# A change to a kernel

A Trainium2 kernel in raw Bass. Each change is traced through the code before it is run; then its result is given, and at the end why.

## The inputs

From the reference program:

~~~python
kernel_name = 'mk_vit_tower_d1_tok_img1024_r4_315dd4'
~~~

The reference program's inputs, by name, type and shape:

~~~text
x: float32 [32, 64, 64, 3]
L0_tok_weight: float32 [256, 768]
L0_attn_Wq: float32 [256, 1024]
L0_attn_Wk: float32 [256, 1024]
L0_attn_Wv: float32 [256, 1024]
L0_attn_Wo: float32 [1024, 256]
L0_attn_bo: float32 [256]
L0_ffn_gate_w: float32 [256, 8]
L0_ffn_gate_b: float32 [8]
L0_ffn_w1: float32 [8, 256, 512]
L0_ffn_b1: float32 [8, 512]
L0_ffn_w2: float32 [8, 256, 512]
L0_ffn_b2: float32 [8, 512]
L0_ffn_wg: float32 [8, 512, 512]
L0_ffn_bg: float32 [8, 512]
L0_ffn_w3: float32 [8, 512, 256]
L0_ffn_b3: float32 [8, 256]
~~~

## The kernel

This version passes the check below. Parts that the changes do not touch are left out, as marked.

~~~python
import concourse.bass as bass
from concourse import mybir
from contextlib import ExitStack
def vit_block_kernel(
    nc: bass.Bass,
    patches: bass.AP,
    tok_w: bass.AP,
    wq: bass.AP,
    wk: bass.AP,
    wv: bass.AP,
    wo: bass.AP,
    bo: bass.AP,
    gate_w: bass.AP,
    gate_b: bass.AP,
    expert_w: bass.AP,
    b3: bass.AP,
    slot_rows: bass.AP,
    out: bass.AP,
    ffn: int,
):
    f32 = mybir.dt.float32
    f32r = mybir.dt.float32r
# ... lines 23 to 25 left out
    ALU = mybir.AluOpType
    ACT = mybir.ActivationFunctionType
    AX = mybir.AxisListType
    P = 128
    TT, _, DC, _ = patches.shape
    TOK = TT * P
    H = tok_w.shape[1]
    HC = H // P
    INNER = wq.shape[1]
    DH = 64
    HEADS = INNER // DH
    IC = INNER // P
    SEQ = 16
    QUAD = 32
    NQ = P // QUAD
    E = gate_w.shape[1]
    TOPK = 2
    FC = ffn // P
    F = ffn
    EW = expert_w.shape[2]
# ... lines 46 to 49 left out
    O_BG = O_W3 + FC * H
    OVER = (TOK * TOPK - 1) // P
    BLOCKS = E + OVER
    ITERS = BLOCKS + 1
    EXTRA = ITERS + 2 - E
    SCALE = 1.0 / ((1.0 / H ** 0.5) * (DC * P) ** 0.5)
    EPS = 1e-5
    BETA = 1.0 / DH ** 0.5
    MASKED = -3.0e38
    CONSTS = 21
    ctx = ExitStack()
    with ctx:
        def sb(name, shape, dt=f32):
            return ctx.enter_context(nc.sbuf_tensor(name, shape, dt))
        def sem(name):
            return ctx.enter_context(nc.semaphore(name))
# ... lines 66 to 80 left out
        gw_sb = sb("gw_sb", [P, HC, E])
# ... lines 82 to 86 left out
        mv = sb("mv", [P, TT, 2])
        vare = sb("vare", [P, TT])
        halved = sb("halved", [P, TT])
        newton = sb("newton", [P, TT, 8])
        rough = sb("rough", [P, TT], i32)
        rstd = sb("rstd", [P, TT])
        nT = sb("nT", [P, HC, TOK])
# ... lines 94 to 100 left out
        lg = sb("lg", [P, TT, E])
# ... lines 102 to 136 left out
        onehot = sb("onehot", [P, TT, 2 * P], f32r)
        eps_c = sb("eps_c", [P, 1])
        zrow = sb("zrow", [P, H])
        xT = sb("xT", [P, HC, 2 * P])
        wv_raw = qT[:, 0:HC * INNER // TOK].rearrange("p a n -> p (a n)").rearrange("p (c n) -> p c n", c=HC)
        wq_raw, wk_raw = (oT[:, a * HC * INNER // TOK:(a + 1) * HC * INNER // TOK].rearrange("p a n -> p (a n)").rearrange("p (c n) -> p c n", c=HC)
                          for a in range(2))
        with nc.sbuf_tensor("wq_parts", [P, 2, HC, INNER], f32r) as wq_parts, \
                nc.sbuf_tensor("wk_parts", [P, 2, HC, INNER], f32r) as wk_parts, \
                nc.sbuf_tensor("nT_parts", [P, 2, HC, TOK], f32r) as nT_parts:
            pass
        ew = sb("ew", [P, 2, EW])
        psA = ctx.enter_context(nc.psum_tensor("psA", [P, 2, 512], f32))
        psB = ctx.enter_context(nc.psum_tensor("psB", [P, 2, 512], f32))
        psC = ctx.enter_context(nc.psum_tensor("psC", [P, 4, 512], f32))
        p_x1, p_x2, p_gat, p_g, p_y = psA[:, 0, :], psA[:, 1, :], psB[:, 0, :], psB[:, 1, :], psC[:, 0, 0:H]
        x_loaded = [sem(f"x_loaded{t}") for t in range(TT)]
        tw_loaded, wv_loaded, wq_loaded, wk_loaded, wo_loaded, small_loaded = (
            sem(n) for n in ("tw_loaded", "wv_loaded", "wq_loaded", "wk_loaded", "wo_loaded", "small_loaded"))
        w12_loaded, wg_loaded, w3_loaded = ([sem(f"{n}{i}") for i in range(2)] for n in ("w12_loaded", "wg_loaded", "w3_loaded"))
        const_ready = sem("const_ready")
        tok_done, h_ready, stats_done, var_ready, newton_ready, rstd_ready, nrm_ready, nTp_done, nT_ready, nTh_ready, nTl_ready = (
            sem(n) for n in ("tok_done", "h_ready", "stats_done", "var_ready", "newton_ready", "rstd_ready", "nrm_ready", "nTp_done", "nT_ready", "nTh_ready", "nTl_ready"))
        v_done, v_evac, q_done, q_evac, k_done, k_evac = (
            sem(n) for n in ("v_done", "v_evac", "q_done", "q_evac", "k_done", "k_evac"))
        sc_done, sc_evac, mx_ready, sub_ready, exp_ready, rs_ready, rr_ready, p_ready, pT_ready = (
            sem(n) for n in ("sc_done", "sc_evac", "mx_ready", "sub_ready", "exp_ready", "rs_ready", "rr_ready", "p_ready", "pT_ready"))
        pv_done, o_ready, oTp_done, oT_ready, wo_done, hb_ready = (
            sem(n) for n in ("pv_done", "o_ready", "oTp_done", "oT_ready", "wo_done", "hb_ready"))
        lg_done, lg_ready, m8_ready, ix_ready, pick_ready, both_ready, absent_ready, cum_done, route, table_ready, slots_ready = (
            sem(n) for n in ("lg_done", "lg_ready", "m8_ready", "ix_ready", "pick_ready", "both_ready", "absent_ready", "cum_done", "route", "table_ready", "slots_ready"))
        prob_step, gth_ready = sem("prob_step"), sem("gth_ready")
        wvh_ready, wvl_ready, wqh_ready, wql_ready, wkh_ready, wkl_ready = (
            sem(n) for n in ("wvh_ready", "wvl_ready", "wqh_ready", "wql_ready", "wkh_ready", "wkl_ready"))
        h1_ready, ixf_ready = sem("h1_ready"), sem("ixf_ready")
        rel_ready, hot_part, hot_ready, gat_done, xT_ready, up2_done, up_done, x2_ready, z_ready = (
            sem(n) for n in ("rel_ready", "hot_part", "hot_ready", "gat_done", "xT_ready", "up2_done", "up_done", "x2_ready", "z_ready"))
        g_done, s_ready, y_done, y_ready, rank_ready, nh_ready, nl_ready = (
            sem(n) for n in ("g_done", "s_ready", "y_done", "y_ready", "rank_ready", "nh_ready", "nl_ready"))
        y_stored = [sem(f"y_stored{i}") for i in range(2)]
        ysel_loaded = [sem(f"ysel_loaded{i}") for i in range(TT)]
        rows_zeroed = sem("rows_zeroed")
        rel_renewed = sem("rel_renewed")
        mix_ready, out_ready, out_stored = sem("mix_ready"), sem("out_ready"), sem("out_stored")
        block = ctx.enter_context(nc.Block())
        PARTS = ((0, 0), (1, 0), (0, 1))
        def half(weights, a):
            return weights[:, :, a * INNER // 2:(a + 1) * INNER // 2]
        def fixed(b):
            return isinstance(b, int)
        def at_least(engine, signal, count):
            if not fixed(count) or count >= 1:
                engine.wait_ge(signal, count)
        def guarded(engine, n_blocks, block_no, stage, *args):
            if fixed(block_no) and block_no < E:
                if block_no >= 0:
                    stage(block_no, *args)
            else:
                with engine.If(n_blocks > block_no):
                    stage(block_no, *args)
        @block.sync
        def _(sp):
# ... lines 199 to 205 left out
            def expert(b):
                return b if fixed(b) else sp.value_load(etabi[0:1, bass.ds(b, 1)], min_val=0, max_val=E - 1)
            def load(e, par, lo, hi, signal):
                sp.dma_start(ew[:, par, lo:hi], expert_w[bass.ds(e, 1), :, lo:hi].rearrange("e p n -> (e p) n")
                             ).then_inc(signal[par], 16)
            def load_w12(b, par):
                load(expert(b), par, 0, O_WG, w12_loaded)
            def load_wg(b, par):
                load(expert(b), par, O_WG, O_W3, wg_loaded)
            def load_w3(b, par):
                e = expert(b)
                load(e, par, O_W3, EW, w3_loaded)
                sp.dma_start(b3_sb[:, par], b3[bass.ds(e, 1), :].rearrange("e h -> (e h)").partition_broadcast(P)
                             ).then_inc(w3_loaded[par], 16)
            sp.wait_ge(q_done, IC)
            sp.wait_ge(k_done, IC)
            sp.wait_ge(v_done, TT)
            for b in range(2):
# ... lines 224 to 226 left out
            def next_w12(b, par):
                sp.wait_ge(up_done, b - 1)
                load_w12(b, par)
            def next_wg(b, par):
                sp.wait_ge(g_done, b - 1)
                load_wg(b, par)
            def next_w3(b, par):
                sp.wait_ge(y_ready, b - 1)
                load_w3(b, par)
            def store_y(b, par):
                sp.wait_ge(y_ready, b + 1)
                sp.dma_start(slot_rows[bass.ds(b * P, P), :], ysb[:, par]).then_inc(y_stored[par], 16)
            sp.wait_ge(rows_zeroed, 16)
            def turn(k, par, n_blocks=None):
                guarded(sp, n_blocks, k + 2, next_w12, par)
                if not fixed(k) or k >= 1:
                    guarded(sp, n_blocks, k + 1, next_wg, 1 - par)
                guarded(sp, n_blocks, k - 2, store_y, par)
                if not fixed(k) or k >= 2:
                    guarded(sp, n_blocks, k, next_w3, par)
# ... lines 247 to 259 left out
        def _(pool):
# ... lines 261 to 264 left out
            nc.gpsimd.memset(zero8[:], 0.0).then_inc(const_ready, 1)
            nc.gpsimd.iota(iotai[:], pattern=[[1, P]], base=0, channel_multiplier=0).then_inc(const_ready, 1)
            nc.gpsimd.iota(prowi[:], pattern=[[0, 1]], base=0, channel_multiplier=1).then_inc(const_ready, 1)
            nc.gpsimd.memset(eps_c[:], EPS).then_inc(const_ready, 1)
            nc.gpsimd.memset(zrow[:], 0.0).then_inc(const_ready, 1)
            pool.wait_ge(const_ready, 9)
# ... lines 271 to 280 left out
            for q in range(NQ):
                m = mask[q * QUAD:(q + 1) * QUAD, 0:SEQ]
                pool.wait_ge(const_ready, 15 + q)
                nc.gpsimd.affine_select(out=m, in_=m, compare_op=ALU.is_gt, fill=MASKED, base=SEQ,
                                        pattern=[[0, SEQ]], channel_multiplier=-1).then_inc(const_ready, 1)
            pool.wait_ge(const_ready, 19)
# ... lines 287 to 296 left out
            def stored(b):
                pool.wait_ge(y_stored[b % 2], 16 * (b // 2 + 1))
# ... lines 299 to 308 left out
        def _(act):
            act.dma_start(bo_sb[:], bo.partition_broadcast(P)).then_inc(small_loaded, 16)
            act.dma_start(gw_sb[:], gate_w.rearrange("(c p) e -> p c e", p=P)).then_inc(small_loaded, 16)
            act.dma_start(gb_sb[:], gate_b.partition_broadcast(P)).then_inc(small_loaded, 16)
            act.wait_ge(const_ready, CONSTS)
            act.dma_start(slot_rows[E * P:BLOCKS * P, :].rearrange("(b p) h -> p b h", p=P),
                          zrow[:].rearrange("p (a h) -> p a h", a=1).broadcast_to([P, OVER, H])).then_inc(rows_zeroed, 16)
            def transposed_out(n, bank):
                act.wait_ge(nTp_done, n + 1)
                t = n % TT
                nc.scalar.activation(nT[:, :, t * P:(t + 1) * P], bank[:, t % 2, 0:HC * P].rearrange("p (c n) -> p c n", c=HC),
                                     ACT.Copy).then_inc(nT_ready, 1)
            def weights_high(raw, parts, a, loaded, signal):
                act.wait_ge(loaded, 16)
                nc.scalar.activation(half(parts[:, 0], a), half(raw, a), ACT.Copy).then_inc(signal, 1)
            def transposed_high(t):
                act.wait_ge(nTp_done, t + 1)
                nc.scalar.activation(nT_parts[:, 0, :, t * P:(t + 1) * P], psB[:, t % 2, 0:HC * P].rearrange("p (c n) -> p c n", c=HC),
                                     ACT.Copy).then_inc(nTh_ready, 1)
            for t in range(TT):
                act.wait_ge(tok_done, t + 1)
                nc.scalar.activation(hbuf[:, t], psA[:, t % 2, 0:H], ACT.Copy, scale=SCALE).then_inc(h_ready, 1)
                if t == 2:
                    weights_high(wv_raw, wv_parts, 0, wv_loaded, wvh_ready)
                    weights_high(wv_raw, wv_parts, 1, wv_loaded, wvh_ready)
            transposed_high(0)
            transposed_high(1)
            weights_high(wq_raw, wq_parts, 0, wq_loaded, wqh_ready)
            transposed_high(2)
            weights_high(wk_raw, wk_parts, 0, wk_loaded, wkh_ready)
            transposed_high(3)
            weights_high(wq_raw, wq_parts, 1, wq_loaded, wqh_ready)
            weights_high(wk_raw, wk_parts, 1, wk_loaded, wkh_ready)
            for c in range(IC):
                act.wait_ge(q_done, c + 1)
                nc.scalar.activation(qT[:, c], psC[:, 2 - 2 * (c % 2), :], ACT.Copy, scale=BETA).then_inc(q_evac, 1)
            def exponentials(t):
                act.wait_ge(sub_ready, t + 1)
                nc.scalar.activation(sc[:, t], sc[:, t], ACT.Exp).then_inc(exp_ready, 1)
            def heads_out(t):
                act.wait_ge(pv_done, t + 1)
                at_least(act, oTp_done, t - 1)
                nc.scalar.activation(o_tok[:, t % 2, 0:512], psC[:, 2, :], ACT.Copy).then_inc(o_ready, 1)
            def heads_transposed(t):
                act.wait_ge(oTp_done, t + 1)
                nc.scalar.activation(oT[:, 0:4, t * P:(t + 1) * P], psB[:, 0, :].rearrange("p (c n) -> p c n", c=4), ACT.Copy
                                     ).then_inc(oT_ready, 1)
            def values_out(t, bank):
                act.wait_ge(v_done, t + 1)
                nc.scalar.activation(v_sb[:, t], psC[:, bank:bank + 2, :].rearrange("p a n -> p (a n)"), ACT.Copy
                                     ).then_inc(v_evac, 1)
            values_out(1, 2)
# ... lines 361 to 378 left out
            def x_out(b):
                act.wait_ge(gat_done, b // 2 + 1)
                nc.scalar.activation(xT[:].rearrange("p c n -> p (c n)"), p_gat, ACT.Copy).then_inc(xT_ready, 1)
            def x2_out(b, par):
                act.wait_ge(up2_done, b + 1)
                act.wait_ge(wg_loaded[par], 8 * (b - par) + 16)
                at_least(act, z_ready, b)
                for c in range(FC):
                    nc.scalar.activation(x2s[:, c], p_x2[:, c * P:(c + 1) * P], ACT.Identity, bias=ew[:, par, O_B2 + c:O_B2 + c + 1]
                                         ).then_inc(x2_ready, 1)
            def silu(b, par):
                act.wait_ge(g_done, b + 1)
                act.wait_ge(w3_loaded[par], 16 * (b - par) + 32)
                at_least(act, y_done, b - 1)
                for c in range(FC):
                    nc.scalar.activation(sT[:, par, c], p_g[:, c * P:(c + 1) * P], ACT.Silu, bias=ew[:, par, O_BG + c:O_BG + c + 1]
                                         ).then_inc(s_ready, 1)
            def turn(k, par, n_blocks=None):
                guarded(act, n_blocks, k, x2_out, par)
                if par == 1:
                    guarded(act, n_blocks, k + 1, x_out)
                guarded(act, n_blocks, k - 1, silu, 1 - par)
            x_out(0)
            for k in range(4):
                turn(k, k % 2)
            act.wait_ge(prob_step, 1)
            nc.scalar.activation(gth[:], gdiff[:], ACT.Tanh, scale=0.5).then_inc(gth_ready, 1)
            act.wait_ge(table_ready, 1)
            n_blocks = act.value_load(nbi[0:1, 0:1], min_val=E, max_val=BLOCKS)
            with act.Fori(2, ITERS // 2) as i:
                for par in range(2):
                    turn(2 * i + par, par, n_blocks)
        @block.vector
        def _(dve):
            def layer_norm(n, source_ready, source_count):
                t = n % TT
                dve.wait_ge(source_ready, source_count)
                nc.vector.bn_stats(stats[:, t], hbuf[:, t]).then_inc(stats_done, 1)
                dve.wait_ge(stats_done, n + 1)
                nc.vector.bn_aggr(mv[:, t], stats[:, t]).then_inc(var_ready, 1)
            def layer_norm_end(n):
                t = n % TT
                v, half, r0 = vare[:, t:t + 1], halved[:, t:t + 1], rough[:, t:t + 1]
                base = 9 * n
                def step(i, instruction):
                    instruction.then_inc(newton_ready, 1)
                    dve.wait_ge(newton_ready, base + i)
                dve.wait_ge(var_ready, n + 1)
                step(1, nc.vector.tensor_scalar(v, mv[:, t, 1:2], EPS, None, ALU.add))
                step(2, nc.vector.tensor_scalar(r0, vare[:, t:t + 1].bitcast(i32), 1, None, ALU.logical_shift_right))
                step(3, nc.vector.tensor_scalar(r0, r0, -1.0, float(0x5f3759df), ALU.mult, ALU.add))
                step(4, nc.vector.tensor_scalar(half, v, -0.5, None, ALU.mult))
                guess = rough[:, t:t + 1].bitcast(f32)
                for a in range(3):
                    square = newton[:, t, 2 * a:2 * a + 1]
                    better = newton[:, t, 2 * a + 1:2 * a + 2] if a < 2 else rstd[:, t:t + 1]
                    step(5 + 2 * a, nc.vector.scalar_tensor_tensor(square, guess, half, guess, ALU.mult, ALU.mult))
                    improved = nc.vector.scalar_tensor_tensor(better, square, 1.5, guess, ALU.add, ALU.mult)
                    if a < 2:
                        step(6 + 2 * a, improved)
                    else:
                        improved.then_inc(rstd_ready, 1)
                    guess = better
                dve.wait_ge(rstd_ready, n + 1)
                nc.vector.tensor_scalar(nrm[:, t], hbuf[:, t], mv[:, t, 0:1], rstd[:, t:t + 1], ALU.subtract, ALU.mult
                                        ).then_inc(nrm_ready, 1)
            def values_out(t):
                dve.wait_ge(v_done, t + 1)
                nc.vector.tensor_copy(v_sb[:, t], psC[:, 2 * (t % 2):2 * (t % 2) + 2, :].rearrange("p a n -> p (a n)")
                                      ).then_inc(v_evac, 1)
            def transposed_low(t):
                dve.wait_ge(nTh_ready, t + 1)
                at = slice(t * P, (t + 1) * P)
                nc.vector.tensor_tensor(nT_parts[:, 1, :, at], psB[:, t % 2, 0:HC * P].rearrange("p (c n) -> p c n", c=HC),
                                        nT_parts[:, 0, :, at].bitcast(f32), ALU.subtract).then_inc(nTl_ready, 1)
            def wq_low(a):
                dve.wait_ge(wqh_ready, a + 1)
                nc.vector.tensor_tensor(half(wq_parts[:, 1], a), half(wq_raw, a), half(wq_parts[:, 0], a).bitcast(f32), ALU.subtract
                                        ).then_inc(wql_ready, 1)
            for t in range(TT):
                layer_norm(t, h_ready, t + 1)
                layer_norm_end(t)
            transposed_low(0)
            transposed_low(1)
            transposed_low(2)
            wq_low(0)
            transposed_low(3)
            wq_low(1)
            values_out(0)
            dve.wait_ge(small_loaded, 48)
            for t in range(TT):
                nc.vector.tensor_tensor(hbuf[:, t], hbuf[:, t], bo_sb[:], ALU.add).then_inc(hb_ready, 1)
            dve.wait_ge(const_ready, CONSTS)
            nc.vector.tensor_scalar(sbase[:], iota[:, 0:E], float(P), None, ALU.mult).then_inc(route, 1)
            for c in range(IC):
                dve.wait_ge(k_done, c + 1)
                nc.vector.tensor_copy(kT[:, c], psC[:, 3 - 2 * (c % 2), :]).then_inc(k_evac, 1)
            def scores_out(t):
                dve.wait_ge(sc_done, 1)
                nc.vector.tensor_tensor(sc[:, t].rearrange("p (u c) k -> p u c k", u=2),
                                        (psA, psB)[t // 2][:, :, t % 2 * IC * QUAD:(t % 2 + 1) * IC * QUAD].rearrange("p u (c k) -> p u c k", c=IC),
                                        mask[:].rearrange("p (a b k) -> p a b k", a=1, b=1).broadcast_to([P, 2, IC, QUAD]),
                                        ALU.add).then_inc(sc_evac, 1)
            def shift(t):
                dve.wait_ge(sc_evac, t + 1)
                nc.vector.tensor_reduce(mx[:, t], sc[:, t], AX.X, ALU.max).then_inc(mx_ready, 1)
                dve.wait_ge(mx_ready, t + 1)
                nc.vector.tensor_tensor(sc[:, t], sc[:, t], mx[:, t].rearrange("p (h a) -> p h a", a=1).broadcast_to([P, HEADS, QUAD]),
                                        ALU.subtract).then_inc(sub_ready, 1)
            def probabilities(t):
                dve.wait_ge(exp_ready, t + 1)
                nc.vector.tensor_reduce(rs[:, t], sc[:, t], AX.X, ALU.add).then_inc(rs_ready, 1)
                dve.wait_ge(rs_ready, t + 1)
                nc.vector.reciprocal(rr[:, t], rs[:, t]).then_inc(rr_ready, 1)
                dve.wait_ge(rr_ready, t + 1)
                nc.vector.tensor_tensor(sc[:, t], sc[:, t], rr[:, t].rearrange("p (h a) -> p h a", a=1).broadcast_to([P, HEADS, QUAD]),
                                        ALU.mult).then_inc(p_ready, 1)
                dve.wait_ge(p_ready, t + 1)
                at_least(dve, pv_done, t - 1)
                nc.vector.transpose(pT[:, t % 2].rearrange("p h k -> p (h k)"), sc[:, t].rearrange("p h k -> p (h k)")
                                    ).then_inc(pT_ready, 1)
            def heads_out(t):
                dve.wait_ge(pv_done, t + 1)
                at_least(dve, oTp_done, t - 1)
                nc.vector.tensor_copy(o_tok[:, t % 2, 512:1024], psC[:, 3, :]).then_inc(o_ready, 1)
            def heads_transposed(t):
                dve.wait_ge(oTp_done, t + 1)
                nc.vector.tensor_copy(oT[:, 4:8, t * P:(t + 1) * P], psB[:, 1, :].rearrange("p (c n) -> p c n", c=4)
                                      ).then_inc(oT_ready, 1)
            def hidden_out(t):
                dve.wait_ge(wo_done, t + 1)
                if t == 0:
                    dve.wait_ge(hb_ready, TT)
                nc.vector.tensor_tensor(hbuf[:, t], psC[:, t % 2, 0:H], hbuf[:, t], ALU.add).then_inc(h1_ready, 1)
                layer_norm(TT + t, h1_ready, t + 1)
            def norm_parts(t):
                dve.wait_ge(nrm_ready, TT + t + 1)
                nc.vector.tensor_copy(nrm_parts[:, 0, t], nrm[:, t]).then_inc(nh_ready, 1)
                dve.wait_ge(nh_ready, t + 1)
                nc.vector.tensor_tensor(nrm_parts[:, 1, t], nrm[:, t], nrm_parts[:, 0, t].bitcast(f32), ALU.subtract
                                        ).then_inc(nl_ready, 1)
# ... lines 520 to 526 left out
            shift(2)
            scores_out(3)
            heads_out(0)
            shift(3)
            heads_transposed(0)
            probabilities(2)
            heads_out(1)
            probabilities(3)
            for t in range(TT - 1):
                hidden_out(t)
                heads_transposed(t + 1)
                layer_norm_end(TT + t)
                norm_parts(t)
                if t + 2 < TT:
                    heads_out(t + 2)
            def choose(t0, t1, bank, done):
                n = t1 - t0
                dve.wait_ge(lg_done, done)
                nc.vector.tensor_tensor(lg[:, t0:t1], psB[:, bank, 0:n * E].rearrange("p (t e) -> p t e", t=n),
                                        gb_sb[:].rearrange("p (a e) -> p a e", a=1).broadcast_to([P, n, E]), ALU.add
                                        ).then_inc(lg_ready, n)
                dve.wait_ge(lg_ready, t1)
                for t in range(t0, t1):
                    nc.vector.max(m8[:, t], lg[:, t]).then_inc(m8_ready, 1)
                for t in range(t0, t1):
                    dve.wait_ge(m8_ready, t + 1)
                    nc.vector.max_index(ix8[:, t], m8[:, t], lg[:, t]).then_inc(ix_ready, 1)
                dve.wait_ge(ix_ready, t1)
                nc.vector.tensor_copy(ixf[:, :, t0:t1], ix8[:, t0:t1, 0:TOPK].rearrange("p t k -> p k t")).then_inc(ixf_ready, n)
                dve.wait_ge(ixf_ready, t1)
                for k in range(TOPK):
                    nc.vector.tensor_tensor(pick[:, k, t0:t1], iota[:, 0:E].rearrange("p (a e) -> p a e", a=1).broadcast_to([P, n, E]),
                                            ixf[:, k, t0:t1].rearrange("p (t a) -> p t a", a=1).broadcast_to([P, n, E]),
                                            ALU.is_equal).then_inc(pick_ready, n)
                dve.wait_ge(pick_ready, TOPK * t1)
                nc.vector.tensor_tensor(both[:, t0:t1], pick[:, 0, t0:t1], pick[:, 1, t0:t1], ALU.add).then_inc(both_ready, n)
                dve.wait_ge(both_ready, t1)
                nc.vector.tensor_scalar(absent[:, t0:t1], both[:, t0:t1], -float(2 * TOK), float(2 * TOK), ALU.mult, ALU.add
                                        ).then_inc(absent_ready, n)
            hidden_out(3)
            layer_norm_end(TT + 3)
            norm_parts(3)
            choose(0, TT - 1, 0, 1)
            choose(TT - 1, TT, 1, 2)
            chain = [1]
            def step(instruction):
                chain[0] += 1
                instruction.then_inc(route, 1)
                dve.wait_ge(route, chain[0])
            cumulated = psC[:, 2, 0:TT * E].rearrange("p (t e) -> p t e", t=TT)
            def over_experts(tile):
                return tile.rearrange("p (a e) -> p a e", a=1).broadcast_to([P, TT, E])
            def of_token(slots):
                for k in range(TOPK):
                    nc.vector.tensor_tensor(pickslot[:, k], pick[:, k], slots, ALU.mult).then_inc(route, 1)
                    chain[0] += 1
                dve.wait_ge(route, chain[0])
            dve.wait_ge(cum_done, 1)
            dve.wait_ge(absent_ready, TT)
            nc.vector.tensor_tensor(rank[:], cumulated, absent[:], ALU.add).then_inc(rank_ready, 1)
            def build_onehot(b, par):
                dve.wait_ge(rank_ready, 1)
                at_least(dve, gat_done, b // 2)
                nc.vector.tensor_copy(rank_b[:, par], rank[:, :, bass.ds(b, 1)].rearrange("p t a -> p (t a)")).then_inc(rel_ready, 1)
                dve.wait_ge(rel_ready, b + 1)
                for t in range(TT):
                    nc.vector.tensor_scalar(onehot[:, t, par * P:(par + 1) * P], iota[:], rank_b[:, par, t:t + 1], None, ALU.is_equal
                                            ).then_inc(hot_ready, 1)
            def build_over_onehot(b, par):
                dve.wait_ge(rel_ready, b + 1)
                dve.wait_ge(gat_done, b // 2)
                for t in range(TT):
                    nc.vector.tensor_scalar(onehot[:, t, par * P:(par + 1) * P], iota[:], rel[:, 0, t:t + 1], None, ALU.is_equal
                                            ).then_inc(hot_part, 1)
                for t in range(TT):
                    dve.wait_ge(hot_part, TT * (b - E) + t + 1)
                    nc.vector.scalar_tensor_tensor(onehot[:, t, par * P:(par + 1) * P], iota[:], rel[:, 1, t:t + 1], onehot[:, t, par * P:(par + 1) * P].bitcast(f32),
                                                   ALU.is_equal, ALU.add).then_inc(hot_ready, 1)
                dve.wait_ge(hot_ready, TT * (b + 1))
                nc.vector.tensor_scalar(rel[:], rel[:], -float(P), None, ALU.add).then_inc(rel_ready, 1)
            def gated(b, par):
                dve.wait_ge(up_done, b + 1)
                at_least(dve, g_done, b - 1)
                for c in range(FC):
                    dve.wait_ge(x2_ready, FC * b + c + 1)
                    multiplied = nc.vector.scalar_tensor_tensor(zT[:, par, c], p_x1[:, c * P:(c + 1) * P], ew[:, par, O_B1 + c:O_B1 + c + 1],
                                                                x2s[:, c], ALU.add, ALU.mult)
                multiplied.then_inc(z_ready, 1)
            def y_out(b, par):
                dve.wait_ge(y_done, b + 1)
                dve.wait_ge(w3_loaded[par], 16 * (b - par) + 32)
                if not fixed(b) or b >= 2:
                    dve.wait_ge(y_stored[par], 8 * (b - par))
                nc.vector.tensor_tensor(ysb[:, par], p_y, b3_sb[:, par], ALU.add).then_inc(y_ready, 1)
            def pair_of(b, onehots):
                onehots(b, 0)
                onehots(b + 1, 1)
            def turn(k, par, onehots, n_blocks=None):
                guarded(dve, n_blocks, k, gated, par)
                if par == 0:
                    guarded(dve, n_blocks, k + 2, pair_of, onehots)
                guarded(dve, n_blocks, k - 2, y_out, par)
# ... lines 629 to 660 left out
            with dve.Fori(2, E // 2 - 1) as i:
                for par in range(2):
                    turn(2 * i + par, par, build_onehot, n_blocks)
            nc.vector.tensor_scalar(rel[:], slotf[:], -float(E * P), None, ALU.add).then_inc(rel_ready, 1)
            with dve.Fori(E // 2 - 1, ITERS // 2) as i:
                for par in range(2):
                    turn(2 * i + par, par, build_over_onehot, n_blocks)
            guarded(dve, n_blocks, BLOCKS - 1, y_out, (BLOCKS - 1) % 2)
            dve.wait_ge(gth_ready, 1)
            nc.vector.tensor_scalar(prob[:, 0], gth[:], 0.5, 0.5, ALU.mult, ALU.add).then_inc(prob_step, 1)
            nc.vector.tensor_scalar(prob[:, 1], gth[:], -0.5, 0.5, ALU.mult, ALU.add).then_inc(prob_step, 1)
            dve.wait_ge(prob_step, 3)
            for t in range(TT):
                dve.wait_ge(ysel_loaded[t], 16 * TOPK)
                nc.vector.scalar_tensor_tensor(hbuf[:, t], ysel[:, 0, t], prob[:, 0, t:t + 1], hbuf[:, t], ALU.mult, ALU.add
                                               ).then_inc(mix_ready, 1)
                dve.wait_ge(mix_ready, t + 1)
                nc.vector.scalar_tensor_tensor(hbuf[:, t], ysel[:, 1, t], prob[:, 1, t:t + 1], hbuf[:, t], ALU.mult, ALU.add
                                               ).then_inc(out_ready, 1)
        @block.tensor
        def _(pe):
            mm = nc.tensor.matmul
            pe.wait_ge(tw_loaded, 16)
            for t in range(TT):
                pe.wait_ge(x_loaded[t], 16)
                if t >= 2:
                    pe.wait_ge(h_ready, t - 1)
                for c in range(DC):
                    last = mm(psA[:, t % 2, 0:H], x_sb[:, t, c], tw_sb[:, c], start=(c == 0), stop=(c == DC - 1))
                last.then_inc(tok_done, 1)
            pe.wait_ge(const_ready, CONSTS)
            def transposes(n, bank):
                t = n % TT
                pe.wait_ge(nrm_ready, n + 1)
                at_least(pe, nTl_ready if n < TT else nT_ready, t - 1)
                for c in range(HC):
                    last = nc.tensor.transpose(bank[:, t % 2, c * P:(c + 1) * P], nrm[:, t, c * P:(c + 1) * P], ident[:])
                last.then_inc(nTp_done, 1)
            def values(t, a):
                bank = 2 * (t == 1) + a
                if a == 0:
                    pe.wait_ge(nTl_ready, t + 1)
                    if t == 1:
                        pe.wait_ge(q_evac, IC - 1)
                        pe.wait_ge(k_evac, IC - 1)
                    if t == 2:
                        pe.wait_ge(q_evac, IC)
                        pe.wait_ge(k_evac, IC)
                    if t == 3:
                        pe.wait_ge(v_evac, 3)
                if t == 0:
                    pe.wait_ge(wvl_ready, a + 1)
                for n, (w, x) in enumerate(PARTS):
                    for c in range(HC):
                        last = mm(psC[:, bank, :], nT_parts[:, x, c, t * P:(t + 1) * P], half(wv_parts[:, w], a)[:, c],
                                  start=(n == 0 and c == 0), stop=(n == 2 and c == HC - 1))
                if a == 1:
                    last.then_inc(v_done, 1)
            transposes(0, psB)
            transposes(1, psB)
            values(0, 0)
            transposes(2, psB)
            values(0, 1)
            transposes(3, psB)
            pe.wait_ge(nTl_ready, TT)
            def project(c, parts, split, bank, done, evacuated):
                if c == 1:
                    pe.wait_ge(v_evac, 1)
                elif c >= 2:
                    pe.wait_ge(evacuated, c - 1)
                pe.wait_ge(split, 1 if c < IC // 2 else 2)
                for n, (w, x) in enumerate(PARTS):
                    for a in range(HC):
                        last = mm(psC[:, bank, :], parts[:, w, a, c * P:(c + 1) * P], nT_parts[:, x, a, :],
                                  start=(n == 0 and a == 0), stop=(n == 2 and a == HC - 1))
                last.then_inc(done, 1)
            def scores(c):
                pe.wait_ge(q_evac, c + 1)
                pe.wait_ge(k_evac, c + 1)
                if c == 0:
                    pe.wait_ge(h_ready, TT)
                for t in range(TT):
                    for j in range(NQ):
                        tok = slice(t * P + j * QUAD, t * P + (j + 1) * QUAD)
                        for u in range(2):
                            last = mm((psA, psB)[t // 2][j * QUAD:(j + 1) * QUAD, u, (t % 2 * IC + c) * QUAD:(t % 2 * IC + c + 1) * QUAD],
                                      qT[u * DH:(u + 1) * DH, c, tok], kT[u * DH:(u + 1) * DH, c, tok], start=True, stop=True)
                if c == IC - 1:
                    last.then_inc(sc_done, 1)
            for c in range(IC):
                project(c, wq_parts, wql_ready, 2 - 2 * (c % 2), q_done, q_evac)
                project(c, wk_parts, wkl_ready, 3 - 2 * (c % 2), k_done, k_evac)
                if c >= 1:
                    scores(c - 1)
            def weigh_values(t, j):
                if j == 0:
                    pe.wait_ge(pT_ready, t + 1)
                    pe.wait_ge(v_evac, max(t, 1) + 1)
                    at_least(pe, o_ready, 2 * t)
                quad = slice(j * QUAD, (j + 1) * QUAD)
                for h in range(HEADS):
                    last = mm(psC[quad, 2 + h // IC, (h % IC) * DH:(h % IC + 1) * DH],
                              pT[quad, t % 2, (h % 2) * IC + h // 2, :], v_sb[quad, t, h * DH:(h + 1) * DH],
                              start=True, stop=True)
                if j == NQ - 1:
                    last.then_inc(pv_done, 1)
            def transpose_heads(t):
                pe.wait_ge(o_ready, 2 * t + 2)
                if t == 0:
                    pe.wait_ge(sc_evac, TT)
                at_least(pe, oT_ready, 2 * t)
                for c in range(IC):
                    last = nc.tensor.transpose(psB[:, c // 4, (c % 4) * P:(c % 4 + 1) * P], o_tok[:, t % 2, c * P:(c + 1) * P], ident[:])
                last.then_inc(oTp_done, 1)
            def project_out(t, c0, c1):
                if c0 == 0:
                    pe.wait_ge(oT_ready, 2 * t + 2)
                    if t == 0:
                        pe.wait_ge(v_evac, TT)
                        pe.wait_ge(wo_loaded, 16)
                    at_least(pe, h1_ready, t - 1)
                for c in range(c0, c1):
                    last = mm(psC[:, t % 2, 0:H], oT[:, c, t * P:(t + 1) * P], wo_sb[:, c], start=(c == 0), stop=(c == IC - 1))
                if c1 == IC:
                    last.then_inc(wo_done, 1)
            def logits(t0, t1, bank):
                pe.wait_ge(nT_ready, t1)
                for t in range(t0, t1):
                    for c in range(HC):
                        last = mm(psB[:, bank, (t - t0) * E:(t - t0 + 1) * E], nT[:, c, t * P:(t + 1) * P], gw_sb[:, c],
                                  start=(c == 0), stop=(c == HC - 1))
                last.then_inc(lg_done, 1)
            values(1, 0)
            scores(IC - 1)
            values(1, 1)
            values(2, 0)
            values(2, 1)
            for t in range(TT):
                weigh_values(t, 0)
                weigh_values(t, 1)
                if t == 0:
                    values(3, 0)
                if t >= 1:
                    project_out(t - 1, 0, 2)
                weigh_values(t, 2)
                if t >= 1:
                    project_out(t - 1, 2, 4)
                weigh_values(t, 3)
                if t >= 1:
                    project_out(t - 1, 4, 8)
                else:
                    values(3, 1)
                if t == TT - 1:
                    transposes(TT, psA)
                    transposes(TT + 1, psA)
                transpose_heads(t)
            project_out(TT - 1, 0, 3)
            transposes(TT + 2, psA)
            project_out(TT - 1, 3, 8)
            pe.wait_ge(small_loaded, 48)
            logits(0, TT - 1, 0)
            transposes(TT + 3, psA)
            logits(TT - 1, TT, 1)
            for t in range(TT + 1):
                pe.wait_ge(both_ready, min(t + 1, TT))
                for a in range(min(t + 1, TT)):
                    last = mm(psC[:, 2, t * E:(t + 1) * E], tri[:] if a == t else ones[:], both[:, a],
                              start=(a == 0), stop=(a == min(t, TT - 1)))
            last.then_inc(cum_done, 1)
            def gather(b):
                pe.wait_ge(hot_ready, TT * (b + 2))
                if fixed(b) and b == 0:
                    pe.wait_ge(nl_ready, TT)
                at_least(pe, xT_ready, b // 2)
                for c in range(HC):
                    for part in range(2):
                        for t in range(TT):
                            last = mm(p_gat[:, c * 2 * P:(c + 1) * 2 * P], nrm_parts[:, part, t, c * P:(c + 1) * P], onehot[:, t],
                                      start=(part == 0 and t == 0), stop=(part == 1 and t == TT - 1))
                last.then_inc(gat_done, 1)
            def up(b, par):
                pe.wait_ge(xT_ready, (b - par) // 2 + 1)
                pe.wait_ge(w12_loaded[par], 8 * (b - par) + 16)
                at_least(pe, z_ready, b)
                for bank, matrix in ((p_x2, O_W2), (p_x1, O_W1)):
                    for f in range(FC):
                        for c in range(HC):
                            at = matrix + c * F + f * P
                            last = mm(bank[:, f * P:(f + 1) * P], ew[:, par, at:at + P], xT[:, c, par * P:(par + 1) * P],
                                      start=(c == 0), stop=(c == HC - 1))
                    last.then_inc(up2_done if bank is p_x2 else up_done, 1)
            def gate(b, par):
                pe.wait_ge(z_ready, b + 1)
                pe.wait_ge(wg_loaded[par], 8 * (b - par) + 16)
                at_least(pe, s_ready, FC * b)
                for g in range(FC):
                    for c in range(FC):
                        at = O_WG + c * F + g * P
                        last = mm(p_g[:, g * P:(g + 1) * P], ew[:, par, at:at + P], zT[:, par, c], start=(c == 0), stop=(c == FC - 1))
                last.then_inc(g_done, 1)
            def down(b, par):
                pe.wait_ge(s_ready, FC * (b + 1))
                pe.wait_ge(w3_loaded[par], 16 * (b - par) + 32)
                at_least(pe, y_ready, b)
                for c in range(FC):
                    last = mm(p_y, sT[:, par, c], ew[:, par, O_W3 + c * H:O_W3 + (c + 1) * H], start=(c == 0), stop=(c == FC - 1))
                last.then_inc(y_done, 1)
            def turn(k, par, n_blocks=None):
                guarded(pe, n_blocks, k, up, par)
                guarded(pe, n_blocks, k - 2, down, par)
                if par == 1:
                    guarded(pe, n_blocks, k + 1, gather)
                guarded(pe, n_blocks, k - 1, gate, 1 - par)
# ... lines 874 to 882 left out
def kernel(**inputs):
# ... lines 884 to 887 left out
    P, PATCH = 128, 16
# ... lines 889 to 895 left out
    def chunks(name):
        w = _np.asarray(inputs["L0_ffn_" + name])
        return w.reshape(e, w.shape[1] // P, P, w.shape[2]).transpose(0, 2, 1, 3).reshape(e, P, -1)
    def columns(name):
        return _np.asarray(inputs["L0_ffn_" + name]).reshape(e, -1, P).transpose(0, 2, 1)
# ... lines 901 to 912 left out
    for name, a in laid.items():
        a = _np.ascontiguousarray(a)
        arrays[f"in_{name}"] = a
        args.append(nc.dram_tensor(f"in_{name}", a.shape, _mybir.dt.from_np(a.dtype), kind="ExternalInput").ap())
    blocks = e + (2 * tokens - 1) // P
    args.append(nc.dram_tensor("slot_rows", (blocks * P, h), _mybir.dt.float32, kind="Internal").ap())
    args.append(nc.dram_tensor("out_0", (tokens, h), _mybir.dt.float32, kind="ExternalOutput").ap())
# ... lines 920 to 923 left out
~~~

## The check

Each version is built for the chip and then run in the instruction-level simulator with its race detector on. The run must end, and the outputs must be finite and agree with the reference within bounds. A version can fail by a data race, a semaphore race, a deadlock, NaN or inf, wrong values, a read of memory that it has not written, or a refusal by the build. The simulator fills memory that was never written with NaN and refuses most reads of bytes that still belong to an earlier tile. The race detector takes semaphore waits and drains, with what follows from them, as order. Queue order serves between TensorE's matmuls and transposes, except in the row-tile case below; on another engine it does not order a compute instruction's write after an earlier compute instruction's read, whatever the distance. It also counts as data races, when nothing orders them, two engines on one PSUM bank and 32-partition quadrant, reads included; two matmuls from different row tiles of one tiling mode into one bank and quadrant; and two Pool instructions in which different Q7 cores both read or both write the same 16 partitions, the cores being counted from each operand's start partition. A wait on an engine's compute instruction covers its earlier compute instructions. Most reads of SBUF or PSUM bytes last written under another tensor's name are refused, padding included.

## Change 1, to the kernel above

~~~diff
--- before.py
+++ after.py
@@ -155,8 +155,8 @@
             sem(n) for n in ("tw_loaded", "wv_loaded", "wq_loaded", "wk_loaded", "wo_loaded", "small_loaded"))
         w12_loaded, wg_loaded, w3_loaded = ([sem(f"{n}{i}") for i in range(2)] for n in ("w12_loaded", "wg_loaded", "w3_loaded"))
         const_ready = sem("const_ready")
-        tok_done, h_ready, stats_done, var_ready, newton_ready, rstd_ready, nrm_ready, nTp_done, nT_ready, nTh_ready, nTl_ready = (
-            sem(n) for n in ("tok_done", "h_ready", "stats_done", "var_ready", "newton_ready", "rstd_ready", "nrm_ready", "nTp_done", "nT_ready", "nTh_ready", "nTl_ready"))
+        tok_done, h_ready, stats_done, var_ready, newton_ready, root_ready, rstd_ready, nrm_ready, nTp_done, nT_ready, nTh_ready, nTl_ready = (
+            sem(n) for n in ("tok_done", "h_ready", "stats_done", "var_ready", "newton_ready", "root_ready", "rstd_ready", "nrm_ready", "nTp_done", "nT_ready", "nTh_ready", "nTl_ready"))
         v_done, v_evac, q_done, q_evac, k_done, k_evac = (
             sem(n) for n in ("v_done", "v_evac", "q_done", "q_evac", "k_done", "k_evac"))
         sc_done, sc_evac, mx_ready, sub_ready, exp_ready, rs_ready, rr_ready, p_ready, pT_ready = (
@@ -328,15 +328,17 @@
             for t in range(TT):
                 act.wait_ge(tok_done, t + 1)
                 nc.scalar.activation(hbuf[:, t], psA[:, t % 2, 0:H], ACT.Copy, scale=SCALE).then_inc(h_ready, 1)
+                act.wait_ge(var_ready, t + 1)
+                nc.scalar.activation(newton[:, t, 0:1], mv[:, t, 1:2], ACT.Sqrt, bias=eps_c[:]).then_inc(root_ready, 1)
                 if t == 2:
                     weights_high(wv_raw, wv_parts, 0, wv_loaded, wvh_ready)
                     weights_high(wv_raw, wv_parts, 1, wv_loaded, wvh_ready)
             transposed_high(0)
             transposed_high(1)
+            transposed_high(2)
             weights_high(wq_raw, wq_parts, 0, wq_loaded, wqh_ready)
-            transposed_high(2)
+            transposed_high(3)
             weights_high(wk_raw, wk_parts, 0, wk_loaded, wkh_ready)
-            transposed_high(3)
             weights_high(wq_raw, wq_parts, 1, wq_loaded, wqh_ready)
             weights_high(wk_raw, wk_parts, 1, wk_loaded, wkh_ready)
             for c in range(IC):
@@ -418,8 +420,20 @@
                 nc.vector.bn_aggr(mv[:, t], stats[:, t]).then_inc(var_ready, 1)
             def layer_norm_end(n):
                 t = n % TT
+                if n < TT:
+                    root, guess, square = (newton[:, t, a:a + 1] for a in range(3))
+                    dve.wait_ge(var_ready, n + 1)
+                    nc.vector.tensor_scalar(halved[:, t:t + 1], mv[:, t, 1:2], -0.5, -0.5 * EPS, ALU.mult, ALU.add).then_inc(newton_ready, 1)
+                    dve.wait_ge(root_ready, n + 1)
+                    nc.vector.reciprocal(guess, root).then_inc(newton_ready, 1)
+                    dve.wait_ge(newton_ready, 3 * n + 2)
+                    nc.vector.scalar_tensor_tensor(square, guess, halved[:, t:t + 1], guess, ALU.mult, ALU.mult).then_inc(newton_ready, 1)
+                    dve.wait_ge(newton_ready, 3 * n + 3)
+                    nc.vector.scalar_tensor_tensor(rstd[:, t:t + 1], square, 1.5, guess, ALU.add, ALU.mult).then_inc(rstd_ready, 1)
+                    normalise(n)
+                    return
                 v, half, r0 = vare[:, t:t + 1], halved[:, t:t + 1], rough[:, t:t + 1]
-                base = 9 * n
+                base = 3 * TT + 8 * (n - TT)
                 def step(i, instruction):
                     instruction.then_inc(newton_ready, 1)
                     dve.wait_ge(newton_ready, base + i)
@@ -439,6 +453,9 @@
                     else:
                         improved.then_inc(rstd_ready, 1)
                     guess = better
+                normalise(n)
+            def normalise(n):
+                t = n % TT
                 dve.wait_ge(rstd_ready, n + 1)
                 nc.vector.tensor_scalar(nrm[:, t], hbuf[:, t], mv[:, t, 0:1], rstd[:, t:t + 1], ALU.subtract, ALU.mult
                                         ).then_inc(nrm_ready, 1)
@@ -458,7 +475,8 @@
             for t in range(TT):
                 layer_norm(t, h_ready, t + 1)
                 layer_norm_end(t)
-            transposed_low(0)
+                if t == 2:
+                    transposed_low(0)
             transposed_low(1)
             transposed_low(2)
             wq_low(0)
@@ -716,12 +734,10 @@
                                   start=(n == 0 and c == 0), stop=(n == 2 and c == HC - 1))
                 if a == 1:
                     last.then_inc(v_done, 1)
-            transposes(0, psB)
-            transposes(1, psB)
+            for t in range(TT):
+                transposes(t, psB)
             values(0, 0)
-            transposes(2, psB)
             values(0, 1)
-            transposes(3, psB)
             pe.wait_ge(nTl_ready, TT)
             def project(c, parts, split, bank, done, evacuated):
                 if c == 1:
@@ -790,8 +806,8 @@
                         last = mm(psB[:, bank, (t - t0) * E:(t - t0 + 1) * E], nT[:, c, t * P:(t + 1) * P], gw_sb[:, c],
                                   start=(c == 0), stop=(c == HC - 1))
                 last.then_inc(lg_done, 1)
+            scores(IC - 1)
             values(1, 0)
-            scores(IC - 1)
             values(1, 1)
             values(2, 0)
             values(2, 1)
~~~

### Trace

1. Hunks in order.
 - Declarations: adds semaphore `root_ready`.
 - ACT token loop: adds `wait_ge(var_ready, t + 1)` and a Sqrt from `mv[:, t, 1:2]`, bias `eps_c`, into `newton[:, t, 0:1]`, incrementing `root_ready`.
 - ACT after the loop: the `transposed_high` and `weights_high` calls are reordered; `nTh_ready`, `wqh_ready`, `wkh_ready`, psB.
 - DVE `layer_norm_end`: for n < TT, a reciprocal and one Newton step over `halved`, `newton` and `rstd`; for n >= TT, `base` becomes `3 * TT + 8 * (n - TT)`.
 - DVE: `normalise` is split out.
 - DVE token loop: `transposed_low(0)` moves inside the loop at `t == 2`.
 - PE: all four `transposes` come before `values(0, 0)`; psB banks 0 and 1, `nTl_ready`, `nTp_done`.
 - PE: `scores(IC - 1)` moves ahead of `values(1, 0)`.

2. Sizes. `hidden_out(3)`, `layer_norm_end(TT + 3)` and `choose(TT - 1, TT, 1, 2)` fix TT at 4, so TOK is 512. The token loops on ACT, DVE and PE each run t = 0..3.

3. Sqrt operands: are all its bytes written? `eps_c` comes from Pool's `memset(eps_c[:], EPS).then_inc(const_ready, 1)`. ACT has already passed `act.wait_ge(const_ready, CONSTS)` with 21, ahead of the `zrow` DMA. Some Pool constant instructions are left out, but 21 is the constant that `zrow` and `ident` users also rely on. `mv[:, t]` comes from `bn_aggr` with `var_ready` at t + 1, which ACT waits for. A `[P, 1]` bias is a legal activation operand. Both engines name `newton` directly. These operands hold.

4. First-phase counts on DVE. Each n < 4 increments `newton_ready` three times: halved, guess, square. For n = 0 the waits are 2 and 3; for n = 2 they are 8 and 9; for n = 3 they are 11 and 12. Value before n is 3n, so 3n + 2 covers halved and guess, and 3n + 3 covers square. `reciprocal` reads `root` after `root_ready` n + 1. `rstd` is read after `rstd_ready` n + 1. These waits close the short chain.

5. Token loop by hand across ACT and DVE.
 - t = 0: PE increments `tok_done` to 1; ACT writes `hbuf[:, 0]`, `h_ready` 1; ACT then waits `var_ready >= 1`. DVE `layer_norm(0, h_ready, 1)` runs bn_stats and bn_aggr, `var_ready` 1. ACT does Sqrt, `root_ready` 1. DVE finishes, `nrm_ready` 1. PE's t = 2 wait on `h_ready >= 1` is met.
 - t = 1: the same, with `var_ready` 2 and `root_ready` 2.
 - t = 2: `h_ready` 3, `var_ready` 3, `root_ready` 3, `nrm_ready` 3. ACT then runs the two `wv` halves after `wv_loaded`.
 So three trips complete on ACT. The question is what DVE does between trip 2 and trip 3.

6. At the end of DVE trip t = 2 comes `transposed_low(0)`, whose first line is `dve.wait_ge(nTh_ready, t + 1)` with 1. Who increments `nTh_ready`? Only `transposed_high`, by `.then_inc(nTh_ready, 1)`. Its first call on ACT, `transposed_high(0)`, stands after `for t in range(TT)`, not within it. So ACT must finish trip t = 3 first.
 ACT trip t = 3: waits `tok_done >= 4`, writes `hbuf[:, 3]`, `h_ready` 4, then `act.wait_ge(var_ready, 4)`. `var_ready` stands at 3. The fourth increment is `bn_aggr` in `layer_norm(3, h_ready, 4)`, which DVE issues only in its trip t = 3, after `transposed_low(0)`.
 Thus DVE waits for `nTh_ready` 1 from ACT, and ACT waits for `var_ready` 4 from DVE. Each engine has its own in-order instruction stream, so neither wait is passed over. The cycle is closed.

7. Could another increment break the cycle? `var_ready` is incremented in `layer_norm` alone; the later calls, n >= 4, are in `hidden_out`, far behind on DVE. The omitted lines 361 to 378 on ACT lie after the loop, and 520 to 526 on DVE lie after `scores_out`, so neither precedes the blocked waits. In the earlier code ACT's loop did not wait for `var_ready`, and DVE reached `transposed_low(0)` only after trip 3; the new wait and the move together form the loop. The stop does not depend on timing.

8. PE side at that point: `transposes(0)` and `transposes(1)` have `at_least` counts -1 and 0, so they issue. `transposes(2, psB)` waits `nTl_ready >= 1`, which comes from the blocked `transposed_low(0)`. PE stalls too and offers no way out: it feeds `nTp_done` 1, which ACT has not reached.

9. Second-phase `base`. Steps run 1, 2, 3, 4, then 5 + 2a for a = 0, 1, 2 giving 5, 7, 9, and 6 + 2a for a < 2 giving 6, 8. That is nine increments of `newton_ready`, against the 8 in the new `base`.
 - n = 4: base 12, value ends at 21; waits 13..21 are right.
 - n = 5: base 20, but value starts at 21. Step 1 raises it to 22 while waiting for 21, which is already met. The shift of `vare` then is not held for the add that writes it, and the Trainium skill states that the pipeline drain does not make a same-engine read-after-write safe.
 - n = 7: base 36 against an actual 39, so three short.
 This would be a data race on `vare`, `rough` and `newton`, but it lies in `hidden_out`'s section after attention, which the stalled engines never reach.

10. Moved PE and ACT work. `transposes(3, psB)` reuses bank 1 after `nTl_ready >= 2`; DVE's `transposed_low(1)` follows its token loop, with `transposed_high(1)` before it on ACT, so that order would be consistent. `scores(IC - 1)` waits `q_evac` and `k_evac` at IC, from earlier projections only; `values(1, 0)` needs IC - 1 of each, already covered. These add nothing to the fault.

11. Weighing. The wait cycle between DVE's `nTh_ready >= 1` at t = 2 and ACT's `var_ready >= 4` at t = 3 holds on every schedule and comes in the first layer norm. The miscounted `base` is a real second fault, but it belongs to n = 5 onward and comes later. The accesses before the stall are ordered by the waits in steps 3 to 5. The forecast is that the run stops in a deadlock.

Verdict before the run: it deadlocks (chance of passing: 2 in 100).

### Result

The version deadlocked.

~~~text
DeadlockException: Deadlock detected!
simulate(): machine quiescent with 35 timeline(s) still parked — deadlock:
  core 0 I-1487: parked on SemWait { wait: SyncWait { sync_type: semaphore, id: 128, ant_name: Some("nTl_ready"), wait_mode: sem_ge_imm, wait_value: Some(1), wait_reg: None }, receive_overhead_ns: 29 }
  core 0 I-385: parked on SemWait { wait: SyncWait { sync_type: semaphore, id: 167, ant_name: Some("wkh_ready"), wait_mode: sem_ge_imm, wait_value: Some(1), wait_reg: None }, receive_overhead_ns: 35 }
  core 0 I-486: parked on SemWait { wait: SyncWait { sync_type: semaphore, id: 120, ant_name: Some("var_ready"), wait_mode: sem_ge_imm, wait_value: Some(4), wait_reg: None }, receive_overhead_ns: 8 }
[cut]
~~~

## Trying a fix

Step 6 finds it: I-486 waiting for `var_ready` 4 is ACT's t = 3 trip. Step 8 explains I-1487, `nTl_ready` 1. I-385, `wkh_ready` 1, is likely Pool downstream; DVE's wait falls in the cut. Step 9's base needs nine per n too.

~~~diff
--- before.py
+++ after.py
@@ -334,5 +334,5 @@
                     weights_high(wv_raw, wv_parts, 0, wv_loaded, wvh_ready)
                     weights_high(wv_raw, wv_parts, 1, wv_loaded, wvh_ready)
-            transposed_high(0)
+                    transposed_high(0)
             transposed_high(1)
             transposed_high(2)
@@ -434,5 +434,5 @@
                     return
                 v, half, r0 = vare[:, t:t + 1], halved[:, t:t + 1], rough[:, t:t + 1]
-                base = 3 * TT + 8 * (n - TT)
+                base = 3 * TT + 9 * (n - TT)
                 def step(i, instruction):
                     instruction.then_inc(newton_ready, 1)
~~~

ACT now raises `nTh_ready` to 1 before it waits for `var_ready` 4. Its `nTp_done` 1 needs only `nrm_ready` 1 and PE's token loop, whose last wait is `h_ready` 2, so no new cycle forms. DVE keeps its early `transposed_low(0)`. Bases 12, 21, 30 and 39 match nine increments each. Remaining risk: left-out Pool and DVE lines, and the accuracy of one Newton step after Sqrt and reciprocal. Chance of passing: 88 in 100.

The patched version passed the check.

The pass confirms that the two edits together remove the deadlock; neither was run alone, nor the patched version on a chip. The patch cures both faults and keeps the early `transposed_low(0)`; ACT's t = 3 trip now stands behind `transposed_high(0)`. Moving `transposed_low(0)` back after DVE's loop would also break the wait cycle, though the `base` would still need its own edit. "needs only `nrm_ready` 1 and PE's token loop" omits `pe.wait_ge(const_ready, CONSTS)`, which ACT has already passed. Naming Pool guesses at left-out lines.

## Why change 1 failed

An engine may wait in its own stream only for an increment that its partner can issue without one standing later in that same stream. In the original kernel ACT's token loop had no `var_ready` wait, and DVE called `transposed_low(0)` after its loop.

A shared counter's base must advance by the number of increments in each call. The original `base = 9 * n` did so.

A chip would hang too: the Trainium skill on debugging hangs names an unsatisfiable set of semaphore waits as a cause. Not run there.

The trace in hindsight. The forecast was right. Step 6 decided it, and step 8's account of PE's stall holds. Step 9's recount holds as well: nine increments per n >= TT, so n = 5 starts at 21 with `base` 20, and n = 7 is three short. The failing run stopped before that code, so the race was not seen. The patched version uses `9 * (n - TT)`. Step 3 leans partly on unseen Pool constants, without effect on the verdict.

To carry over. When a wait on another engine is added or moved, follow both streams in order, trip by trip in a loop, and check that no awaited increment stands behind a wait that itself needs something later in the waiting engine's stream.
